# A change to a kernel

A Trainium2 kernel in raw Bass. Each change is traced through the code before it is run; then its result is given, and at the end why.

## The inputs

From the reference program:

~~~python
kernel_name = 'mk_conv_attn_hybrid_d2_conv_nchw128_r4_a0959e'
~~~

The reference program's inputs, by name, type and shape:

~~~text
x: float32 [32, 32, 16, 25]
L0_conv_A_learned: float32 [25, 25]
L0_conv_A_flat: float32 [25, 25]
L0_conv_A_intra: float32 [25, 25]
L0_conv_A_inter: float32 [25, 25]
L0_conv_Wgc: float32 [32, 32]
L0_conv_bn_gc: float32 [4, 32]
L0_conv_Wb1: float32 [8, 32]
L0_conv_bn_b1: float32 [4, 8]
L0_conv_Wt1: float32 [8, 8, 5]
L0_conv_bn_t1: float32 [4, 8]
L0_conv_Wb2: float32 [8, 32]
L0_conv_bn_b2: float32 [4, 8]
L0_conv_Wt2: float32 [8, 8, 5]
L0_conv_bn_t2: float32 [4, 8]
L0_conv_Wb3: float32 [8, 32]
L0_conv_bn_b3: float32 [4, 8]
L0_conv_bn_p3: float32 [4, 8]
L0_conv_Wb4: float32 [8, 32]
L0_conv_bn_b4: float32 [4, 8]
L1_attn_rotation_params: float32 [1024]
L1_attn_entangle_params: float32 [1024]
L1_attn_Wq: float32 [32, 32]
L1_attn_Wk: float32 [32, 32]
L1_attn_Wv: float32 [32, 32]
L1_ffn_W: float32 [32, 32]
L1_ffn_V: float32 [32, 32]
L1_ffn_gamma: float32 [32]
L1_ffn_beta: float32 [32]
~~~

## The kernel

This version passes the check below. Parts that the changes do not touch are left out, as marked.

~~~python
from contextlib import ExitStack
import numpy as np
import concourse.bass as bass
from concourse import mybir
F32 = mybir.dt.float32
BF16 = mybir.dt.bfloat16
I32 = mybir.dt.int32
ALU = mybir.AluOpType
ACT = mybir.ActivationFunctionType
B, C, T, V = 32, 32, 16, 25
N = T * V
NB = 4
G = B // NB
PAIRS = G // 2
P = NB * C
BR, CB, K = 4, C // 4, 5
CH = C // 2
TT, MT = 4, 100
# ... lines 19 to 29 left out
FULL = N // P
TAIL = N - FULL * P
TILES = NB * FULL + 1
UNITS = FULL + 1
PROB = TILES * N
# ... lines 35 to 45 left out
LATE_W = _place(0, ("center", P), ("mean", P), ("wT", P), ("w", P), ("vT", P), ("avg4", P), ("tail_ones", P),
                ("mix", P), ("branch", P), ("taps", 2 * P), ("middle", P), ("rotT", P), ("wqT", P), ("entT", P),
                ("wkT", P), ("wvT", P), ("sel", C))
ALL_W = _place(LATE_W, ("al", MT), ("alT", MT), ("intraT", MT), ("interT", MT), ("flatT", MT), ("ident", P),
               ("bn_g", 3), ("bn_b", 3), ("bn_m", 3), ("bn_v", 3), ("keep", 3), ("pass", 3), ("not_first", 1),
               ("third", 1), ("gamma", 1), ("beta", 1), ("eps", 1), ("ones", C))
def build(nc, x_tok, x, consts, out):
    with ExitStack() as ctx:
        def sb(name, shape, dt=F32):
            return ctx.enter_context(nc.sbuf_tensor(name, shape, dt))
        def sem(name):
            return ctx.enter_context(nc.semaphore(name))
        cst = sb("cst", [P, ALL_W])
        def c_(name, rows=P):
            o, w = COLUMNS[name]
            return cst[0:rows, o:o + w]
        t0 = sb("t0", [P, G, N])
        vst = sb("vst", [P, G, TILES, C])
        vt = sb("vt", [P, G, P])
        kf, qf = (sb(name, [P, G, N]) for name in ("kf", "qf"))
        ek, eq = (sb(name, [P, G, N], BF16) for name in ("ek", "eq"))
        ul = sb("ul", [P, 2, L, G // 2, NC])
        yb = sb("yb", [P, L + 1, G, NC])
        ys, yd = (sb(name, [P, G, NC])[:, :, :] for name in ("ys", "yd"))
        outs = kf
        arena = sb("arena", [P, ARENA])
# ... lines 72 to 77 stand in the diff
        wc = sb("wc", [P, P])
        flag = sb("flag", [1, 1], I32)
        ps = ctx.enter_context(nc.psum_tensor("ps", [P, 8, 512], F32))
        sq = [sb(f"sq{h}", [P, N])[:, :] for h in range(2)]
        aq = prep[:, 0:2 * P].rearrange("p (k n) -> p k n", k=2)
        mlo = prep[0:MT, 2 * P:2 * P + 2 * MT].rearrange("p (k n) -> p k n", k=2)
# ... lines 84 to 101 left out
        rden = piece(N)
        es = piece(N)
        ep = piece(3 * N // 2, BF16).rearrange("p (s n) -> p s n", n=N)
        sqk, sqq = sq, rstd
        assert cut[0] <= ARENA
        prob = [arena[:, o:o + PROB].rearrange("p (k n) -> p k n", k=TILES) for o in (0, at_1)]
        nrm, sq2 = sq
        rs2 = prep[:, 0:N]
        def col(n, w=1, rows=P):
            return small[0:rows, n:n + w]
        rowsum, dmax, dln, dcol = (col(n, 1, MT) for n in range(4))
        bn_ln, bn_r, bn_s, bn_ms, bn_h = (col(4 + 3 * n, 3) for n in range(5))
        bn_s2, bn_h2 = col(19, 3), col(22, 3)
        mv, tot, nvar, lnv, rsv, scl, shf, okc = (
# ... lines 116 to 140 stand in the diff
            sem(n) for n in ("bn_c", "bn_pe", "bn_act", "primed", "cmp_c", "cmp_pe", "flag_ok", "added"))
        start_ok = [sem("start_ok0"), sem("start_ok1")]
        seeded = [sem("seeded0"), sem("seeded1")]
        pre = [sem("pre0"), sem("pre1")]
        y_ok = [sem("y_ok0"), sem("y_ok1")]
        E_LOADS = 2 * 2 * NB
# ... lines 147 to 155 left out
        TAIL_BANK, PV_BANK, SUM_BANK, NORM_BANK = 4, 5, 6, 7
# ... lines 157 to 159 left out
        def step_slot(h, p):
            return ps[:, 4 * h + p // 3, SLOT * (p % 3):SLOT * (p % 3 + 1)]
        def seed_count(sweep, s):
            return s // 3 + 1 + (PLACES // 3 + 1) * sweep - 1 if sweep else (s - SKIP - 1) // 3 + 1
        def y_half(h, s):
# ... lines 165 to 170 stand in the diff
        def at(t, g):
            return t[:, bass.ds(g, 1), :].rearrange("p o n -> p (o n)")
        block = ctx.enter_context(nc.Block())
        @block.sync
        def _(sp):
            sp.dma_start(cst[:, LATE_W:], consts[:, LATE_W:]).then_inc(early_in, 16)
            def load_tokens(i):
                sp.dma_start(xks[0:MT], x_tok[2 * i:2 * i + 2].rearrange("g p n -> p g n")).then_inc(x_tok_in, 16)
            def spread_entropies(i):
                sp.wait_ge(e_ready, i + 1)
                for par in range(2):
                    for n, dst in enumerate((ek, eq)):
                        o = 2 * C * par + C * n
                        for b in range(NB):
                            sp.dma_start(dst[C * b + EP * n:C * b + EP * n + EP, 2 * i + par, :],
                                         ep[o + RB * b:o + RB * b + EP, 2, :]).then_inc(e_in, 16)
# ... lines 187 to 200 stand in the diff
                    for g in range(4 * h, 4 * h + 4, OUT_G):
                        sp.dma_start(out[g:g + OUT_G].rearrange("g p n -> p g n"),
                                     outs[:, g:g + OUT_G, :]).then_inc(out_done, 16)
                sp.wait_ge(out_done, 16 * (G // OUT_G) * sums)
            store_output(1)
            sp.wait_ge(flag_ok, 1)
            with sp.If(sp.value_load(flag[0:1, 0:1], min_val=0, max_val=1) != 0):
                store_output(2)
        @block.gpsimd
        def _(pool):
            fills = [(zp[h][:, o:o + PAD], 0.0) for h in range(2) for o in (0, PAD + N)]
            fills += [(t[:, :, :].rearrange("p g n -> p (g n)").bitcast(F32), TWO_ONES) for t in (ek, eq)]
            fills += [(vst[:, :, :, C - 1:C].rearrange("p g t o -> p (g t o)"), 1.0)]
# ... lines 214 to 218 left out
            pool.wait_ge(early_in, 16)
            def square_parts(i):
                a, b, f = (ep[:, s, :] for s in range(3))
                pool.wait_ge(es_ready, 2 * i + 2)
                if i:
                    pool.wait_ge(e_in, 16 * E_LOADS * i)
                nc.gpsimd.tensor_tensor(a, es, c_("not_first").to_broadcast([P, N]), ALU.mult).then_inc(e_step, 1)
                pool.wait_ge(e_step, 3 * i + 1)
                nc.gpsimd.tensor_tensor(es, es, a, ALU.add).then_inc(e_step, 1)
                pool.wait_ge(e_step, 3 * i + 2)
                nc.gpsimd.tensor_tensor(b, es, c_("third").to_broadcast([P, N]), ALU.mult).then_inc(e_step, 1)
                pool.wait_ge(e_step, 3 * i + 3)
                nc.gpsimd.tensor_tensor(f, es, b, ALU.add).then_inc(e_ready, 1)
            def tail_values(g):
                pool.wait_ge(v_ready, g + 1)
                nc.gpsimd.tensor_tensor(
# ... lines 235 to 241 stand in the diff
        @block.scalar
        def _(act):
            nc.scalar.preload_act_table_set("natural_log_exp_and_others")
            act.wait_ge(early_in, 16)
            nc.scalar.activation(dd, c_("al", MT), ACT.Abs, accum_out=rowsum)
# ... lines 247 to 249 left out
            nc.scalar.activation(bn_r, bn_ln, ACT.Exp, scale=-0.5).then_inc(act_c, 1)
# ... lines 251 to 253 left out
            nc.scalar.activation(dcol, dln, ACT.Exp, scale=-0.5).then_inc(act_c, 1)
            act.wait_ge(bn_ready, 1)
            def y_relu(i):
                for par in range(2):
                    act.wait_ge(mixed, 2 * i + par + 1)
                    nc.scalar.activation(y4[par], ps[:, 2 * par + 1, 0:N], ACT.Relu, bias=bn_h2[:, S_GC:S_GC + 1],
                                         scale=bn_s2[:, S_GC:S_GC + 1]).then_inc(y_ready, 1)
            def z_part(par, lo, hi, f):
                return nc.scalar.activation(zp[par][lo:hi, PAD:PAD + N], ps[lo:hi, 2 * par, 0:N], f,
                                            bias=bn_h2[lo:hi, S_Z:S_Z + 1], scale=bn_s2[lo:hi, S_Z:S_Z + 1])
            def branches(i):
                for par in range(2):
                    act.wait_ge(branched, 2 * i + par + 1)
                    z_part(par, 0, 96, ACT.Relu).then_inc(zp_ready, 1)
                for par in range(2):
                    z_part(par, 96, P, ACT.Identity).then_inc(plain_ready, 1)
            def t_relu(i):
                for par in range(2):
                    g = 2 * i + par
                    act.wait_ge(ts_ready, g + 1)
                    nc.scalar.activation(at(t0, g), ts[par], ACT.Relu,
                                         bias=bn_h2[:, S_POST:S_POST + 1]).then_inc(t0_ready, 1)
            def squares(i):
                for par in range(2):
                    act.wait_ge(centered, 2 * i + par + 1)
                    nc.scalar.activation(sq[par], ps[:, 4 + 2 * par, 0:N], ACT.Square).then_inc(sq_ready, 1)
            def inverse_roots(i):
# ... lines 281 to 284 left out
                for par in range(2):
                    act.wait_ge(ln_ready, 2 * i + par + 1)
                    nc.scalar.activation(rstd[par], rstd[par], ACT.Exp, scale=-0.5).then_inc(rstd_ready, 1)
            def kq_copies(i):
                for par in range(2):
                    g = 2 * i + par
                    act.wait_ge(kq_done, g + 1)
                    for dst, s, n, ready in ((kf, sqk, 4, k1_ready), (qf, sqq, 5, q1_ready)):
                        nc.scalar.copy(dst[:, g, :], ps[:, n + 2 * par, 0:N])
                        nc.scalar.activation(s[par], ps[:, n + 2 * par, 0:N], ACT.Square).then_inc(ready, 1)
            def v_copy(g, bank):
                act.wait_ge(v_done, g + 1)
                nc.scalar.copy(vst[:, g, :, 0:C - 1],
                               ps[:, bank, 0:TILES * C].rearrange("p (t c) -> p t c", c=C)[:, :, 0:C - 1]).then_inc(
                                   v_ready, 1)
            def v_copies(i):
                for par in range(2):
                    v_copy(2 * i + par, 2 * par)
            def e_copy(i, par):
                act.wait_ge(e_done, 2 * i + par + 1)
                if i:
                    act.wait_ge(e_ready, i)
                lo, hi = 2 * C * par, 2 * C * (par + 1)
                nc.scalar.copy(es[lo:hi], ps[lo:hi, 5 + 2 * par, 0:N]).then_inc(es_ready, 1)
# ... lines 309 to 318 stand in the diff
            for i in range(PAIRS - 1):
                squares(i)
                y_relu(i + 1)
                inverse_roots(i)
                branches(i + 1)
                kq_copies(i)
                v_copies(i)
# ... lines 326 to 340 stand in the diff
                    act.wait_ge(centered2, g + 1)
                    nc.scalar.activation(sq2, ps[:, bank, 0:N], ACT.Square).then_inc(sq2_ready, 1)
                elif step == 1:
                    act.wait_ge(var2_done, g + 1)
                    if g > 0:
                        act.wait_ge(u2_ready, g)
                    nc.scalar.activation(rs2, ps[:, bank, 0:N], ACT.Ln, bias=c_("eps")).then_inc(ln2_ready, 1)
                else:
# ... lines 349 to 355 stand in the diff
                nc.scalar.activation(rden, rden, ACT.Exp, scale=-1.0).then_inc(rden_ready, 1)
            def weights(g):
# ... lines 358 to 390 stand in the diff
            last_reciprocals()
            for step in range(1, 3):
                norm2(G - 2, step)
            for step in range(3):
                norm2(G - 1, step, LAST_NORM)
            act.wait_ge(bn_c, 3)
            nc.scalar.activation(lnv, nvar, ACT.Ln, bias=c_("eps"), scale=-1.0).then_inc(bn_act, 1)
            act.wait_ge(bn_act, 1)
            nc.scalar.activation(rsv, lnv, ACT.Exp, scale=-0.5).then_inc(bn_act, 1)
# ... lines 400 to 407 left out
            for h in range(2):
                act.wait_ge(bn_c, 5)
                nc.scalar.activation(y_half(h, SKIP + 1), ul[:, h, SKIP, :, :].rearrange("p g c -> p (g c)"),
                                     ACT.Sigmoid, bias=shf, scale=scl).then_inc(y_ok[h], 1)
# ... lines 412 to 422 left out
        def _(dve):
# ... lines 424 to 428 left out
            dve.wait_ge(early_in, 16)
# ... lines 430 to 432 left out
            link(nc.vector.tensor_scalar(dd, c_("ident", MT)[:, 0:MT], dcol, None, ALU.mult))
            link(nc.vector.tensor_tensor(bn_s, bn_r, c_("bn_g"), ALU.mult))
            link(nc.vector.tensor_tensor(bn_ms, bn_s, c_("bn_m"), ALU.mult))
            link(nc.vector.tensor_tensor(bn_h, c_("bn_b"), bn_ms, ALU.subtract))
            dve.wait_ge(pe_c, 1)
            link(nc.vector.scalar_tensor_tensor(out=ia, in0=ps[0:MT, 2, 0:MT], scalar=dcol,
                                                in1=c_("ident", MT)[:, 0:MT], op0=ALU.mult, op1=ALU.add))
            link(nc.vector.tensor_tensor(bn_h2, bn_h, c_("keep"), ALU.mult))
            link(nc.vector.tensor_tensor(bn_s, bn_s, c_("keep"), ALU.mult))
            link(nc.vector.tensor_tensor(bn_s2, bn_s, c_("pass"), ALU.add))
            dve.sem_inc(bn_ready, 1)
            dve.wait_ge(pe_c, 3)
            nc.vector.tensor_copy(mlo[:, 0, :], ps[0:MT, 2, 0:MT])
# ... lines 446 to 457 stand in the diff
                    dve.wait_ge(v_mixed, 2 * i + par + 1)
                    nc.vector.tensor_copy(y0[par], ps[:, 2 * par, 0:N]).then_inc(y0_ready, 1)
            def tap_inputs(i):
                for par in range(2):
                    g = 2 * i + par
                    z = zp[par]
                    dve.wait_ge(zp_ready, g + 1)
                    nc.vector.tensor_tensor(mx[par][64:96, :], z[64:96, PAD - V:PAD - V + N],
# ... lines 466 to 472 stand in the diff
                    nc.vector.tensor_tensor(mid, mid, mx[par][64:96, :], ALU.max).then_inc(pooled, 1)
            def add_x(i):
                for par in range(2):
                    dve.wait_ge(tapped, 2 * i + par + 1)
                    nc.vector.scalar_tensor_tensor(out=ts[par], in0=ps[:, 2 * par + 1, 0:N],
                                                   scalar=bn_s2[:, S_POST:S_POST + 1], in1=at(t0, 2 * i + par),
                                                   op0=ALU.mult, op1=ALU.add).then_inc(ts_ready, 1)
            def norm(i):
                for par in range(2):
                    g = 2 * i + par
                    dve.wait_ge(rstd_ready, g + 1)
                    nc.vector.tensor_tensor(xl[par], ps[:, 4 + 2 * par, 0:N], rstd[par],
                                            ALU.mult).then_inc(xl_ready, 1)
            y_copy(0)
            dve.wait_ge(pe_c, 6)
            nc.vector.tensor_copy(aq[:, 0, :], ps[:, 6, 0:P])
            nc.vector.tensor_copy(aq[:, 1, :], ps[:, 7, 0:P]).then_inc(prep_done, 1)
            tap_inputs(0)
            dve.wait_ge(wc_done, 1)
# ... lines 492 to 515 stand in the diff
                if g > 0:
                    dve.wait_ge(t1_ready, g)
                nc.vector.tensor_tensor(nrm, ps[:, bank, 0:N], rden, ALU.mult).then_inc(nrm_ready, 1)
            def residual(g):
                dve.wait_ge(nrm_ready, g + 1)
                nc.vector.tensor_tensor(at(t0, g), at(t0, g), nrm, ALU.add).then_inc(t1_ready, 1)
            def project2(g, bank=NORM_BANK):
                dve.wait_ge(wx_done, g + 1)
                dve.wait_ge(rs2_ready, g + 1)
                nc.vector.tensor_tensor(ul[:, g // 4, :, g % 4, :],
                                        ps[:, bank, 0:N].rearrange("p (c s) -> p s c", s=L),
                                        rs2.rearrange("p (c s) -> p s c", s=L), ALU.mult).then_inc(u2_ready, 1)
            def stats(g):
                dve.wait_ge(u2_ready, g + 1)
# ... lines 530 to 542 stand in the diff
            unscaled(G - 1)
            stats(G - 3)
            quotient(G - 1, LAST_W2)
            residual(G - 1)
            for g in range(G - 2, G):
                project2(g, LAST_WX[g])
# ... lines 549 to 552 left out
            dve.wait_ge(stat_ready, G)
            blink(nc.vector.bn_aggr(mv, stat[:, :, :].rearrange("p g s -> p (g s)")))
            blink(nc.vector.scalar_tensor_tensor(out=mv[:, 1:2], in0=mv[:, 0:1], scalar=mv[:, 0:1], in1=mv[:, 1:2],
                                                 op0=ALU.mult, op1=ALU.add))
            nc.vector.memset(yb[:, 0, :, :], 0.0)
            dve.wait_ge(bn_pe, 1)
            nc.vector.tensor_scalar(tot, ps[:, SMALL_BANK, 0:2], -1.0, None, ALU.mult).then_inc(bn_pe, 1)
            dve.wait_ge(bn_pe, 2)
            blink(nc.vector.scalar_tensor_tensor(out=nvar, in0=tot[:, 0:1], scalar=tot[:, 0:1], in1=tot[:, 1:2],
                                                 op0=ALU.mult, op1=ALU.add))
            dve.wait_ge(bn_act, 2)
            blink(nc.vector.tensor_tensor(scl, rsv, c_("gamma"), ALU.mult))
            blink(nc.vector.scalar_tensor_tensor(out=shf, in0=tot[:, 0:1], scalar=scl, in1=c_("beta"),
                                                 op0=ALU.mult, op1=ALU.add))
            def seed(h, sweep, lo, hi):
                o = SLOT * (place(sweep, lo) % 3)
                nc.vector.tensor_scalar(ps[:, 4 * h + place(sweep, lo) // 3, o:o + SLOT * (hi - lo)],
                                        ul[:, h, lo:hi, :, :].rearrange("p s g c -> p (s g c)"),
                                        scl, shf, ALU.mult, ALU.add).then_inc(seeded[h], 1)
# ... lines 572 to 610 left out
            nc.vector.tensor_tensor(yd, yb[:, L, :, :], ys, ALU.subtract).then_inc(cmp_c, 1)
            dve.wait_ge(cmp_c, 2)
            nc.vector.tensor_tensor(ys, yd, yd, ALU.mult).then_inc(cmp_c, 1)
# ... lines 614 to 619 left out
            with dve.If(dve.value_load(flag[0:1, 0:1], min_val=0, max_val=1) != 0):
# ... lines 621 to 628 left out
                dve.wait_ge(out_done, 16 * (G // OUT_G))
                add_residual(2 * L - SKIP + L * (NC - 2))
        @block.tensor
        def _(pe):
            mm_ = nc.tensor.matmul
            def warm():
                mm_(ps[0:PAD, 4, 0:PAD], zp[0][:, 0:PAD], zp[0][:, 0:PAD], start=True, stop=True)
# ... lines 636 to 639 left out
            mm_(ps[0:MT, 2, 0:MT], t2, dd, start=True, stop=True).then_inc(pe_c, 1)
# ... lines 641 to 643 left out
            mm_(ps[0:MT, 2, 0:MT], c_("intraT", MT), ia, start=True, stop=True).then_inc(pe_c, 1)
            mm_(ps[0:MT, 3, 0:MT], c_("interT", MT), ia, start=True, stop=True).then_inc(pe_c, 1)
# ... lines 646 to 648 left out
            mm_(ps[0:MT, 0, 0:MT], c_("flatT", MT), t2, start=True, stop=True).then_inc(pe_c, 1)
# ... lines 650 to 652 left out
            def mix_v(i):
                pe.wait_ge(x_tok_in, 16 * i + 16)
                for par in range(2):
                    if i > 0:
                        pe.wait_ge(plain_ready, 2 * i + par - 1)
                    if i > 1:
                        pe.wait_ge(v_ready, 2 * i + par - 3)
                    for tt in range(TT):
                        for h in range(2):
                            o = P * tt + NB * CH * h
                            last = mm_(ps[NB * CH * h:NB * CH * (h + 1), 2 * par, MT * tt:MT * tt + MT],
                                       xk[par][0:MT, o:o + NB * CH], mlo[:, h, :], start=True, stop=True,
                                       skip_group_check=True)
                    last.then_inc(v_mixed, 1)
            def mix_c(i):
                for par in range(2):
                    pe.wait_ge(y0_ready, 2 * i + par + 1)
                    if i > 0:
                        pe.wait_ge(ts_ready, 2 * i + par - 1)
                    mm_(ps[:, 2 * par + 1, 0:N], c_("mix"), y0[par], start=True, stop=True).then_inc(mixed, 1)
            def branches(i):
                for par in range(2):
                    pe.wait_ge(y_ready, 2 * i + par + 1)
                    mm_(ps[:, 2 * par, 0:N], c_("branch"), y4[par], start=True, stop=True).then_inc(branched, 1)
            def taps(i, pars=(0, 1)):
                for par in pars:
# ... lines 679 to 684 stand in the diff
                    pe.wait_ge(plain_ready, 2 * i + par + 1)
                    mm_(ps[:, 2 * par + 1, 0:N], c_("middle"), zp[par][:, PAD:PAD + N],
                        start=False, stop=True).then_inc(tapped, 1)
            def center(i):
                for par in range(2):
                    g = 2 * i + par
                    pe.wait_ge(t0_ready, g + 1)
                    if i > 0:
                        pe.wait_ge(k1_ready, g - 1)
                    mm_(ps[:, 4 + 2 * par, 0:N], c_("center"), at(t0, g), start=True, stop=True).then_inc(centered, 1)
            def variance(i):
                for par in range(2):
                    g = 2 * i + par
                    pe.wait_ge(sq_ready, g + 1)
                    if i > 0:
                        pe.wait_ge(es_ready, g - 1)
                    mm_(ps[:, 5 + 2 * par, 0:N], c_("mean"), sq[par], start=True, stop=True).then_inc(var_done, 1)
            def project_kq(i):
                for par in range(2):
                    pe.wait_ge(xl_ready, 2 * i + par + 1)
                    mm_(ps[:, 4 + 2 * par, 0:N], aq[:, 1, :], xl[par], start=True, stop=True)
                    mm_(ps[:, 5 + 2 * par, 0:N], aq[:, 0, :], xl[par], start=True, stop=True).then_inc(kq_done, 1)
            def value_products(g, bank):
                for k in range(FULL):
                    mm_(ps[:, bank, P * k:P * k + P], xl[g % 2][:, P * k:P * k + P], c_("ident"),
                        start=True, stop=True, skip_group_check=True)
                for b in range(NB):
                    last = mm_(ps[C * b:C * b + C, bank, P * FULL:P * FULL + C], xl[g % 2][:, N - C:N],
                               c_("ident")[:, C * b:C * b + C], start=True, stop=True, skip_group_check=True)
                last.then_inc(v_done, 1)
# ... lines 715 to 717 left out
            def entropies(i):
                pe.wait_ge(q1_ready, 2 * i + 2)
                for par in range(2):
                    for n, s in enumerate((sqk, sqq)):
                        o = 2 * C * par + C * n
                        last = mm_(ps[o:o + C, 5 + 2 * par, 0:N], c_("sel"), s[par], start=True, stop=True,
                                   skip_group_check=True)
                    last.then_inc(e_done, 1)
            def project_v(i):
                for par in range(2):
                    g = 2 * i + par
                    pe.wait_ge(k1_ready, g + 1)
                    value_products(g, 4 + 2 * par)
                    pe.wait_ge(q1_ready, g + 1)
                    for n, s in enumerate((sqk, sqq)):
                        o = 2 * C * par + C * n
                        last = mm_(ps[o:o + C, 5 + 2 * par, 0:N], c_("sel"), s[par], start=True, stop=True,
                                   skip_group_check=True)
                    last.then_inc(e_done, 1)
            mix_v(0)
            pe.wait_ge(late_in, 16)
            mix_c(0)
# ... lines 740 to 751 stand in the diff
                mix_c(i + 1)
                variance(i)
                branches(i + 1)
                project_kq(i)
                for par in range(2):
                    values_early(i, par)
                    taps(i + 1, (par,))
# ... lines 759 to 770 stand in the diff
                for b in range(NB):
                    r = slice(C * b, C * b + 2 * EP)
# ... lines 773 to 778 stand in the diff
                        skip_group_check=True)
                for b in range(NB):
# ... lines 781 to 787 stand in the diff
                pe.wait_ge(p_ready, UNITS * g + k + 1)
                for b in range(NB):
                    mm_(ps[C * b:C * b + C, PV_BANK, 0:N], vst[:, g, NB * k + b, :], prob[g % 2][:, NB * k + b, :],
                        start=(k == 0), stop=False, skip_group_check=True)
            def tail_products(g):
                pe.wait_ge(vt_ready, g + 1)
                pe.wait_ge(p_ready, UNITS * (g + 1))
                mm_(ps[:, PV_BANK, 0:N], vt[:, g, :], prob[g % 2][:, TILES - 1, :], start=False, stop=True,
# ... lines 796 to 807 stand in the diff
                if g > 0 and bank == NORM_BANK:
                    pe.wait_ge(u2_ready, g)
                mm_(ps[:, bank, 0:N], c_("center"), t0[:, g, :], start=True, stop=True).then_inc(centered2, 1)
            def variance2(g, bank=NORM_BANK):
                pe.wait_ge(sq2_ready, g + 1)
                mm_(ps[:, bank, 0:N], c_("mean"), sq2, start=True, stop=True).then_inc(var2_done, 1)
            def project2(g, bank=NORM_BANK):
                if bank == NORM_BANK:
                    pe.wait_ge(ln2_ready, g + 1)
                mm_(ps[:, bank, 0:N], wc[:, :], t0[:, g, :], start=True, stop=True).then_inc(wx_done, 1)
            center(PAIRS - 1)
            scores(0, 0)
            variance(PAIRS - 1)
            scores(0, 1)
# ... lines 822 to 852 stand in the diff
            products(G - 1, 2)
            tail_products(G - 1)
            center2(G - 2)
            spread_sums(G - 1)
            mix_values(G - 1, LAST_W2)
            variance2(G - 2)
            project2(G - 2, LAST_WX[G - 2])
            center2(G - 1, LAST_NORM)
            variance2(G - 1, LAST_NORM)
            project2(G - 1, LAST_WX[G - 1])
            def prime(bank):
                mm_(ps[:, bank, 0:PRIMED], ek[:, 0, 0:P], ek[:, 0:2, :].rearrange("p b n -> p (b n)")[:, 0:PRIMED],
                    start=True, stop=True).then_inc(primed, 1)
            def fill():
                mm_(ps[:, FILL_BANK, 0:FILL], ek[:, 0, 0:P], ek[:, 0, 0:FILL], start=True, stop=True)
            pe.wait_ge(bn_c, 2)
            mm_(ps[:, SMALL_BANK, 0:2], c_("avg4"), mv, start=True, stop=True).then_inc(bn_pe, 1)
            for bank in PRIME_ORDER:
                prime(bank)
            for _ in range(FILLS_FIRST):
                fill()
            def step(h, sweep, s):
                mm_(step_slot(h, place(sweep, s)), c_("vT"), y_half(h, s), start=False, stop=True,
# ... lines 876 to 893 left out
            mm_(ps[0:1, SMALL_BANK, 0:1], okc, c_("ones")[:, 0:1], start=True, stop=True).then_inc(cmp_pe, 1)
# ... lines 895 to 904 left out
def _constants(i):
# ... lines 906 to 912 left out
    put("ident", np.eye(P, dtype=f))
# ... lines 914 to 964 left out
    put("wvT", _blocks(i["L1_attn_Wv"].T, NB))
# ... lines 966 to 971 left out
def kernel(**inputs):
# ... lines 973 to 980 left out
    args = [nc.dram_tensor(k, a.shape, F32, kind="ExternalInput").ap() for k, a in arrays.items()]
    out = nc.dram_tensor("out", (G, P, N), F32, kind="ExternalOutput").ap()
# ... lines 983 to 985 left out
~~~

## The check

Each version is built for the chip and then run in the instruction-level simulator with its race detector on. The run must end, and the outputs must be finite and agree with the reference within bounds. A version can fail by a data race, a semaphore race, a deadlock, NaN or inf, wrong values, a read of memory that it has not written, or a refusal by the build. The simulator fills memory that was never written with NaN and refuses most reads of bytes that still belong to an earlier tile.

## Change 1, to the kernel above

~~~diff
--- before.py
+++ after.py
@@ -72,6 +72,8 @@
         w2 = sb("w2", [P, P])
         last_row, rest = (sb(name, [P, P]) for name in ("last_row", "rest"))
         us = sb("us", [P, N])
+        sums = sb("sums", [P, N])
+        scaled = nc.dram_tensor("scaled", [G, P, N], F32, kind="Internal").ap()
         prep = sb("prep", [P, 2 * P + 5 * MT])
         small = sb("small", [P, 64])
         stat = sb("stat", [P, G, 6])
@@ -116,25 +118,25 @@
             col(25, 2), col(27, 2), *(col(n) for n in range(29, 35)))
         S_GC, S_Z, S_POST = 0, 1, 2
         plain_ready = sem("plain_ready")
-        early_in, late_in, x_tok_in, x_in, e_in, out_done = (
-            sem(n) for n in ("early_in", "late_in", "x_tok_in", "x_in", "e_in", "out_done"))
+        early_in, late_in, x_tok_in, x_in, e_in, sums_out, sums_in, out_done = (
+            sem(n) for n in ("early_in", "late_in", "x_tok_in", "x_in", "e_in", "sums_out", "sums_in", "out_done"))
         zeroed, abs_done, dve_c, act_c, pe_c, mlo_ready, prep_done, bn_ready, rows_ready, w2_made, w2_ready = (
             sem(n) for n in ("zeroed", "abs_done", "dve_c", "act_c", "pe_c", "mlo_ready", "prep_done", "bn_ready",
                              "rows_ready", "w2_made", "w2_ready"))
-        (v_mixed, y0_ready, mixed, y_ready, branched, zp_ready, mx_ready, u_ready, pooled, tapped, ts_ready,
+        (v_mixed, y0_ready, mixed, y_ready, branched, zp_ready, mx_ready, u_ready, u_pool, pooled, tapped, ts_ready,
          t0_ready) = (
             sem(n) for n in ("v_mixed", "y0_ready", "mixed", "y_ready", "branched", "zp_ready", "mx_ready",
-                             "u_ready", "pooled", "tapped", "ts_ready", "t0_ready"))
+                             "u_ready", "u_pool", "pooled", "tapped", "ts_ready", "t0_ready"))
         (centered, sq_ready, var_done, ln_ready, rstd_ready, xl_ready, kq_done, k1_ready, q1_ready,
-         v_done, v_ready, vt_ready, e_done, es_ready, e_step, e_ready) = (
+         k_squared, q_copied, v_done, v_ready, vt_ready, e_done, es_ready, e_step, e_ready) = (
             sem(n) for n in ("centered", "sq_ready", "var_done", "ln_ready", "rstd_ready", "xl_ready", "kq_done",
-                             "k1_ready", "q1_ready", "v_done", "v_ready", "vt_ready", "e_done", "es_ready", "e_step",
+                             "k1_ready", "q1_ready", "k_squared", "q_copied", "v_done", "v_ready", "vt_ready", "e_done", "es_ready", "e_step",
                              "e_ready"))
-        (s_done, e1_done, p_ready, pv_done, us_ready, spread_done, w2_done, rden_ready, nrm_ready, t1_ready) = (
-            sem(n) for n in ("s_done", "e1_done", "p_ready", "pv_done", "us_ready", "spread_done", "w2_done",
+        (s_done, st_done, e1_done, et_done, p_ready, pv_done, us_ready, spread_done, w2_done, rden_ready, nrm_ready, t1_ready) = (
+            sem(n) for n in ("s_done", "st_done", "e1_done", "et_done", "p_ready", "pv_done", "us_ready", "spread_done", "w2_done",
                              "rden_ready", "nrm_ready", "t1_ready"))
-        wc_done, wc_ready, centered2, sq2_ready, var2_done, ln2_ready, rs2_ready, wx_done, u2_ready, stat_ready = (
-            sem(n) for n in ("wc_done", "wc_ready", "centered2", "sq2_ready", "var2_done", "ln2_ready", "rs2_ready",
+        wc_done, wc_ready, centered2, cen_ready, sq2_ready, var2_done, ln2_ready, rs2_ready, wx_done, u2_ready, stat_ready = (
+            sem(n) for n in ("wc_done", "wc_ready", "centered2", "cen_ready", "sq2_ready", "var2_done", "ln2_ready", "rs2_ready",
                              "wx_done", "u2_ready", "stat_ready"))
         log_ready = sem("log_ready")
         bn_c, bn_pe, bn_act, primed, cmp_c, cmp_pe, flag_ok, added = (
@@ -165,6 +167,7 @@
             return yb[:, s, 4 * h:4 * h + 4, :].rearrange("p g c -> p (g c)")
         def apart(eng):
             eng.wait_ge(early_in, 16)
+        POOL_TAPS = (2, 3)
         def tap_input(par, j, k):
             o = PAD + V * OUTER[k] * (j + 1)
             return tap_in[par][j][C * k:C * k + C, :], zp[par][C * j:C * j + C, o:o + N]
@@ -187,14 +190,22 @@
             load_tokens(0)
             sp.dma_start(cst[:, 0:LATE_W], consts[:, 0:LATE_W]).then_inc(late_in, 16)
             sp.dma_start(t0[:, :, :], x.rearrange("g p n -> p g n")).then_inc(x_in, 16)
-            for i in range(2):
+            for i in range(PAIRS - 1):
                 sp.wait_ge(v_mixed, 2 * i + 2)
                 load_tokens(i + 1)
-            spread_entropies(0)
-            sp.wait_ge(v_mixed, 6)
-            load_tokens(3)
-            for i in range(1, PAIRS):
+            for i in range(PAIRS):
                 spread_entropies(i)
+            def spread_sums(g):
+                sp.wait_ge(us_ready, g + 1)
+                sp.dma_start(scaled[g], us[:, :]).then_inc(sums_out, 16)
+                sp.wait_ge(sums_out, 16 * (g + 1))
+                if g > 0:
+                    sp.wait_ge(rden_ready, g)
+                for b in range(NB):
+                    sp.dma_start(sums[C * b:C * b + C, :],
+                                 scaled[g, C * b + C - 1:C * b + C, :].partition_broadcast(C)).then_inc(sums_in, 16)
+            for g in range(G - 2):
+                spread_sums(g)
             def store_output(sums):
                 for h in range(2):
                     sp.wait_ge(added, LAST_STEP_ADDS * (sums - 1) + L + h)
@@ -235,7 +246,19 @@
                     vt[:, g, :].rearrange("p (b c) -> p b c", b=NB),
                     vst[:, g, TILES - 1:TILES, :].to_broadcast([P, NB, C]),
                     c_("tail_ones").rearrange("p (b c) -> p b c", b=NB), ALU.mult).then_inc(vt_ready, 1)
+            def tap_inputs(i):
+                if i > 1:
+                    pool.wait_ge(e_ready, i - 1)
+                for par in range(2):
+                    pool.wait_ge(zp_ready, 2 * i + par + 1)
+                    for k in POOL_TAPS:
+                        last = nc.gpsimd.tensor_copy(*tap_input(par, 1, k))
+                    last.then_inc(u_pool, 1)
+                pool.wait_ge(u_pool, 2 * i + 2)
+            tap_inputs(0)
             for i in range(PAIRS):
+                if i < PAIRS - 1:
+                    tap_inputs(i + 1)
                 for par in range(2):
                     tail_values(2 * i + par)
                 square_parts(i)
@@ -309,10 +332,13 @@
             def e_copies(i):
                 for par in range(2):
                     e_copy(i, par)
-            def v_and_e(i):
-                for par in range(2):
-                    v_copy(2 * i + par, 4 + 2 * par)
-                    e_copy(i, par)
+            def kq_squares(i):
+                for par in range(2):
+                    g = 2 * i + par
+                    act.wait_ge(kq_done, g + 1)
+                    nc.scalar.activation(sqk[par], ps[:, 4 + 2 * par, 0:N], ACT.Square).then_inc(k_squared, 1)
+                    act.wait_ge(q_copied, par + 1)
+                    nc.scalar.activation(sqq[par], ps[:, 5 + 2 * par, 0:N], ACT.Square).then_inc(q1_ready, 1)
             y_relu(0)
             branches(0)
             t_relu(0)
@@ -326,15 +352,20 @@
                 t_relu(i + 1)
                 e_copies(i)
             def inner(g, q):
-                act.wait_ge(s_done, UNITS * g + q + 1)
-                if q < FULL:
-                    src, dst = ps[:, 0:NB, 0:N], prob[g % 2][:, NB * q:NB * q + NB, :]
-                else:
-                    src, dst = ps[:, TAIL_BANK, 0:N], prob[g % 2][:, TILES - 1, :]
-                nc.scalar.activation(dst, src, ACT.Exp, scale=2.0).then_inc(e1_done, 1)
+                act.wait_ge(s_done, FULL * g + q + 1)
+                nc.scalar.activation(prob[g % 2][:, NB * q:NB * q + NB, :], ps[:, 0:NB, 0:N], ACT.Exp,
+                                     scale=2.0).then_inc(e1_done, 1)
+            def inner_tail(g):
+                act.wait_ge(st_done, g + 1)
+                nc.scalar.activation(prob[g % 2][:, TILES - 1, :], ps[:, TAIL_BANK, 0:N], ACT.Exp,
+                                     scale=2.0).then_inc(et_done, 1)
             def outer(g, q):
-                act.wait_ge(e1_done, UNITS * g + q + 1)
-                p = prob[g % 2][:, NB * q:min(NB * q + NB, TILES), :]
+                act.wait_ge(e1_done, FULL * g + q + 1)
+                p = prob[g % 2][:, NB * q:NB * q + NB, :]
+                nc.scalar.activation(p, p, ACT.Exp).then_inc(p_ready, 1)
+            def outer_tail(g):
+                act.wait_ge(et_done, g + 1)
+                p = prob[g % 2][:, TILES - 1, :]
                 nc.scalar.activation(p, p, ACT.Exp).then_inc(p_ready, 1)
             def norm2(g, step, bank=NORM_BANK):
                 if step == 0:
@@ -349,7 +380,7 @@
                     act.wait_ge(ln2_ready, g + 1)
                     nc.scalar.activation(rs2, rs2, ACT.Exp, scale=-0.5).then_inc(rs2_ready, 1)
             def last_reciprocals():
-                act.wait_ge(spread_done, G)
+                act.wait_ge(spread_done, 2)
                 act.wait_ge(nrm_ready, G - 1)
                 nc.scalar.activation(rden, ps[:, SUM_BANK, 0:N], ACT.Ln).then_inc(log_ready, 1)
                 act.wait_ge(log_ready, 1)
@@ -358,33 +389,30 @@
                 if g > 1:
                     act.wait_ge(pv_done, g - 1)
                 inner(g, 0)
+                inner_tail(g - 1)
+                outer(g - 1, 2)
+                outer_tail(g - 1)
                 if g > 2:
                     norm2(g - 3, 1)
-                outer(g - 1, 2)
-                if g > 2:
                     norm2(g - 3, 2)
                 inner(g, 1)
-                outer(g - 1, 3)
                 outer(g, 0)
                 inner(g, 2)
                 outer(g, 1)
-                if g > 1:
-                    norm2(g - 2, 0)
-                inner(g, 3)
             squares(PAIRS - 1)
             inner(0, 0)
             inverse_roots(PAIRS - 1)
             inner(0, 1)
             outer(0, 0)
-            kq_copies(PAIRS - 1)
+            kq_squares(PAIRS - 1)
             inner(0, 2)
             outer(0, 1)
-            v_and_e(PAIRS - 1)
-            inner(0, 3)
+            e_copies(PAIRS - 1)
             for g in range(1, G):
                 weights(g)
+            inner_tail(G - 1)
             outer(G - 1, 2)
-            outer(G - 1, 3)
+            outer_tail(G - 1)
             for step in range(1, 3):
                 norm2(G - 3, step)
             norm2(G - 2, 0)
@@ -446,12 +474,6 @@
             link(nc.vector.tensor_copy(t2, ps[0:MT, 3, 0:MT]))
             dve.wait_ge(pe_c, 4)
             nc.vector.tensor_copy(mlo[:, 1, :], ps[0:MT, 0, 0:MT]).then_inc(mlo_ready, 1)
-            nc.vector.tensor_copy(
-                last_row[:, :].rearrange("p (b c) -> p b c", b=NB),
-                c_("ident").rearrange("p (b c) -> p b c", b=NB)[:, :, C - 1:C].to_broadcast([P, NB, C])).then_inc(
-                    rows_ready, 1)
-            dve.wait_ge(rows_ready, 1)
-            nc.vector.tensor_tensor(rest[:, :], c_("ident"), last_row[:, :], ALU.subtract).then_inc(rows_ready, 1)
             dve.wait_ge(zeroed, 4)
             def y_copy(i):
                 for par in range(2):
@@ -466,7 +488,8 @@
                                             z[64:96, PAD + V:PAD + V + N], ALU.max).then_inc(mx_ready, 1)
                     for j in range(2):
                         for k in range(len(OUTER)):
-                            last = nc.vector.tensor_copy(*tap_input(par, j, k))
+                            if j == 0 or k not in POOL_TAPS:
+                                last = nc.vector.tensor_copy(*tap_input(par, j, k))
                         last.then_inc(u_ready, 1)
                     dve.wait_ge(mx_ready, g + 1)
                     mid = z[64:96, PAD:PAD + N]
@@ -492,24 +515,53 @@
             nc.vector.tensor_copy(wc[:, :], ps[:, 5, 0:P]).then_inc(wc_ready, 1)
             dve.wait_ge(x_in, 16)
             add_x(0)
-            dve.wait_ge(w2_made, 1)
-            nc.vector.tensor_copy(w2[:, :], ps[:, 4, 0:P]).then_inc(w2_ready, 1)
+            nc.vector.tensor_copy(
+                last_row[:, :].rearrange("p (b c) -> p b c", b=NB),
+                c_("ident").rearrange("p (b c) -> p b c", b=NB)[:, :, C - 1:C].to_broadcast([P, NB, C])).then_inc(
+                    rows_ready, 1)
+            dve.wait_ge(rows_ready, 1)
+            nc.vector.tensor_tensor(rest[:, :], c_("ident"), last_row[:, :], ALU.subtract).then_inc(rows_ready, 1)
             for i in range(PAIRS - 1):
                 y_copy(i + 1)
                 norm(i)
                 tap_inputs(i + 1)
                 add_x(i + 1)
             norm(PAIRS - 1)
+            for par in range(2):
+                dve.wait_ge(kq_done, G - 1 + par)
+                nc.vector.tensor_copy(qf[:, G - 2 + par, :], ps[:, 5 + 2 * par, 0:N]).then_inc(q_copied, 1)
+                dve.wait_ge(k_squared, par + 1)
+                nc.vector.tensor_copy(kf[:, G - 2 + par, :], ps[:, 4 + 2 * par, 0:N]).then_inc(k1_ready, 1)
+            for par in range(2):
+                dve.wait_ge(v_done, G - 1 + par)
+                nc.vector.tensor_copy(vst[:, G - 2 + par, :, 0:C - 1],
+                                      ps[:, 4 + 2 * par, 0:TILES * C].rearrange("p (t c) -> p t c", c=C)[
+                                          :, :, 0:C - 1]).then_inc(v_ready, 1)
+            dve.wait_ge(w2_made, 1)
+            nc.vector.tensor_copy(w2[:, :], ps[:, SUM_BANK, 0:P]).then_inc(w2_ready, 1)
             def unscaled(g):
                 dve.wait_ge(pv_done, g + 1)
                 if g > 0:
                     dve.wait_ge(w2_done, g)
+                    if g < G - 1:
+                        dve.wait_ge(sums_out, 16 * g)
                 nc.vector.tensor_copy(us[:, :], ps[:, PV_BANK, 0:N]).then_inc(us_ready, 1)
             def reciprocals(g):
-                dve.wait_ge(spread_done, g + 1)
                 if g > 0:
                     dve.wait_ge(nrm_ready, g)
-                nc.vector.reciprocal(rden, ps[:, SUM_BANK, 0:N]).then_inc(rden_ready, 1)
+                if g < G - 2:
+                    dve.wait_ge(sums_in, 16 * NB * (g + 1))
+                    nc.vector.reciprocal(rden, sums[:, :]).then_inc(rden_ready, 1)
+                else:
+                    dve.wait_ge(spread_done, 1)
+                    nc.vector.reciprocal(rden, ps[:, SUM_BANK, 0:N]).then_inc(rden_ready, 1)
+            def squares2(g):
+                dve.wait_ge(centered2, g + 1)
+                if g > 0:
+                    dve.wait_ge(var2_done, g)
+                nc.vector.tensor_copy(sq2, ps[:, NORM_BANK, 0:N]).then_inc(cen_ready, 1)
+                dve.wait_ge(cen_ready, g + 1)
+                nc.vector.tensor_tensor(sq2, sq2, sq2, ALU.mult).then_inc(sq2_ready, 1)
             def quotient(g, bank=SUM_BANK):
                 dve.wait_ge(w2_done, g + 1)
                 dve.wait_ge(rden_ready, g + 1)
@@ -530,13 +582,16 @@
                 nc.vector.bn_stats(stat[:, g, :], ul[:, g // 4, :, g % 4, :]).then_inc(stat_ready, 1)
             for g in range(1, G):
                 if g > 1:
+                    reciprocals(g - 2)
                     quotient(g - 2)
                     residual(g - 2)
                 if g > 2:
                     project2(g - 3)
                     stats(g - 3)
                 unscaled(g - 1)
-                reciprocals(g - 1)
+                if g > 1:
+                    squares2(g - 2)
+            reciprocals(G - 2)
             quotient(G - 2)
             residual(G - 2)
             project2(G - 3)
@@ -679,6 +734,8 @@
                     o = COLUMNS["taps"][0]
                     for j in range(2):
                         pe.wait_ge(u_ready, 2 * (2 * i + par) + j + 1)
+                        if j:
+                            pe.wait_ge(u_pool, 2 * i + par + 1)
                         mm_(ps[:, 2 * par + 1, 0:N], cst[:, o + P * j:o + P * j + P], tap_in[par][j],
                             start=(j == 0), stop=False)
                     pe.wait_ge(pooled, 2 * i + par + 1)
@@ -740,12 +797,9 @@
             mm_(ps[:, 6, 0:P], c_("rotT"), c_("wqT"), start=True, stop=True).then_inc(pe_c, 1)
             mm_(ps[:, 7, 0:P], c_("entT"), c_("wkT"), start=True, stop=True).then_inc(pe_c, 1)
             mm_(ps[:, 5, 0:P], c_("center"), c_("wT"), start=True, stop=True).then_inc(wc_done, 1)
-            pe.wait_ge(rows_ready, 2)
-            mm_(ps[:, 4, 0:P], rest[:, :], c_("wvT"), start=True, stop=True).then_inc(w2_made, 1)
             branches(0)
             pe.wait_ge(prep_done, 1)
             taps(0)
-            pe.wait_ge(w2_ready, 1)
             for i in range(PAIRS - 1):
                 mix_v(i + 1)
                 center(i)
@@ -759,12 +813,11 @@
                 entropies(i)
             def scores(g, q):
                 if q == 0:
+                    pe.wait_ge(k1_ready, g + 1)
                     pe.wait_ge(q1_ready, g + 1)
                     pe.wait_ge(e_in, 16 * E_LOADS * (g // 2 + 1))
-                    if g > 0:
-                        pe.wait_ge(e1_done, UNITS * (g - 1) + FULL)
-                else:
-                    pe.wait_ge(e1_done, UNITS * g + q)
+                if FULL * g + q:
+                    pe.wait_ge(e1_done, FULL * g + q)
                 for b in range(NB):
                     mm_(ps[:, b, 0:N], kf[C * b:C * b + C, g, P * q:P * q + P], qf[C * b:C * b + C, g, :],
                         start=True, stop=False)
@@ -773,6 +826,8 @@
                     last = mm_(ps[:, b, 0:N], ek[r, g, P * q:P * q + P], eq[r, g, :], start=False, stop=True)
                 last.then_inc(s_done, 1)
             def tail_scores(g):
+                if g > 0:
+                    pe.wait_ge(et_done, g)
                 for b in range(NB):
                     o = slice(C * b, C * b + C)
                     mm_(ps[o, TAIL_BANK, 0:N], kf[o, g, N - C:N], qf[o, g, :], start=True, stop=False,
@@ -781,7 +836,7 @@
                     r = slice(C * b, C * b + 2 * EP)
                     last = mm_(ps[C * b:C * b + C, TAIL_BANK, 0:N], ek[r, g, N - C:N], eq[r, g, :], start=False,
                                stop=True, skip_group_check=True)
-                last.then_inc(s_done, 1)
+                last.then_inc(st_done, 1)
             def products(g, k):
                 if k == 0 and g > 0:
                     pe.wait_ge(us_ready, g)
@@ -796,12 +851,16 @@
                     skip_group_check=True).then_inc(pv_done, 1)
             def spread_sums(g):
                 pe.wait_ge(us_ready, g + 1)
-                if g > 0:
-                    pe.wait_ge(nrm_ready, g)
+                pe.wait_ge(nrm_ready, g)
                 mm_(ps[:, SUM_BANK, 0:N], last_row[:, :], us[:, :], start=True, stop=True).then_inc(spread_done, 1)
             def mix_values(g, bank=SUM_BANK):
-                if bank == SUM_BANK:
+                if g == 0:
+                    pe.wait_ge(w2_ready, 1)
+                elif g == G - 2:
                     pe.wait_ge(rden_ready, g + 1)
+                elif bank == SUM_BANK:
+                    pe.wait_ge(nrm_ready, g)
+                pe.wait_ge(us_ready, g + 1)
                 mm_(ps[:, bank, 0:N], w2[:, :], us[:, :], start=True, stop=True).then_inc(w2_done, 1)
             def center2(g, bank=NORM_BANK):
                 pe.wait_ge(t1_ready, g + 1)
@@ -822,31 +881,35 @@
             project_kq(PAIRS - 1)
             scores(0, 2)
             project_v(PAIRS - 1)
+            scores(1, 0)
             pe.wait_ge(v_ready, G)
             tail_scores(0)
-            scores(1, 0)
             pe.wait_ge(es_ready, G)
+            pe.wait_ge(rows_ready, 2)
+            mm_(ps[:, SUM_BANK, 0:P], rest[:, :], c_("wvT"), start=True, stop=True).then_inc(w2_made, 1)
             products(0, 0)
             pe.wait_ge(wc_ready, 1)
             for g in range(1, G):
                 scores(g, 1)
+                if g > 2:
+                    variance2(g - 3)
                 products(g - 1, 1)
                 if g > 1:
                     mix_values(g - 2)
                 if g > 2:
                     project2(g - 3)
                 scores(g, 2)
-                tail_scores(g)
                 products(g - 1, 2)
                 tail_products(g - 1)
+                if g < G - 1:
+                    scores(g + 1, 0)
+                tail_scores(g)
+                if g == G - 1:
+                    spread_sums(g - 1)
                 if g > 1:
                     center2(g - 2)
-                if g < G - 1:
-                    scores(g + 1, 0)
-                spread_sums(g - 1)
                 products(g, 0)
-                if g > 1:
-                    variance2(g - 2)
+            variance2(G - 3)
             products(G - 1, 1)
             mix_values(G - 2)
             project2(G - 3)
~~~

### Trace

1. Hunks. Constants: G=8, PAIRS=4, N=400, FULL=3, UNITS=4; TAIL, PV, SUM, NORM banks are 4, 5, 6, 7.
- New SBUF `sums` [128,400] (1600 bytes per partition) and DRAM `scaled` [8,128,400].
- Eight new semaphores; `POOL_TAPS = (2, 3)`.
- SP: all token loads before `spread_entropies`; new `spread_sums` (us → scaled → sums) for g=0..5.
- Pool: `tap_inputs` writes `tap_in[par][1]` rows 64:128 and raises `u_pool`.
- ACT: `kq_squares` on banks 4..7; tail split onto `st_done`/`et_done`; `spread_done` wait 2; `weights` reordered; `norm2(g-2, 0)` dropped.
- DVE: `last_row`/`rest` and the `w2` copy moved (now bank 6); last pair's q, k, v copies; `reciprocals` from `sums`; `squares2`.
- PE: `u_pool` wait; `w2` matmul moved, early `w2_ready` wait removed; new `scores`, `tail_scores`, `mix_values` waits; loop reordered.

2. SP order. Can the later `spread_entropies(0)` block? It now follows `v_mixed` 6, from `mix_v(2)`, which needs `x_tok_in` 48, `plain_ready` 4 and `v_ready` 2. None needs `e_in`. The first `e_in` waiter is `square_parts(1)` at 256; `tap_inputs(3)` follows it and feeds `taps(3)`, a PE trip later than `mix_v(2)`. No cycle forms.

3. Pool taps. Source is `zp[par][32:64]`, shifted into the pads; DVE's in-place max writes rows 64:96, so the rows differ. Are the pads written first? `zp_ready` 1 descends from `branched`, `y_ready`, `mixed`, `y0_ready`, and `y_copy(0)` follows `dve.wait_ge(zeroed, 4)`; the pads are the first four fills (the increment lines are left out). Is `tap_in` overwritten under PE? `zp_ready` for pair i+1 needs `branches(i+1)`, issued after `taps(i)`, and the Trainium skill, "TensorE: Matmul & The Clock Gate", states matmuls finish in program order. ACT's next write of `zp` follows the same `branched`, after `taps(i)` waited `u_pool` 2i+2. Both operands are SBUF, which GpSimd may touch. On a GpSimd copy from rows 32:64 to 64:96, the Trainium skill does not say; the point stays open.

4. Removed early block. The `w2_ready` wait had kept `variance(0)`'s bank 5 write behind DVE's `wc` copy. Now `variance(0)` waits `sq_ready` 1 ← `centered` 1 ← `t0_ready` 1 ← `ts_ready` 1, raised by `add_x(0)`. That instruction follows the `wc` copy on VectorE's queue, which the Trainium skill, "PSUM — Partial Sum Buffer", calls strict FIFO. Banks 6 and 7 remain under `prep_done`. The moved `last_row` copy reads `ident`, loaded under `early_in`, and `rest` waits `rows_ready` 1.

5. Last pair (g=6,7). Do ACT and DVE share a bank? For par 0, after `kq_done` 7, ACT squares bank 4 while DVE copies bank 5; DVE reads bank 4 after `k_squared` 1, ACT reads bank 5 after `q_copied` 1. Par 1 repeats this on banks 6 and 7. `k1_ready` gets 1..6 from ACT and 7, 8 from DVE, each behind `k_squared`, which ACT raises after its own six. `v_ready` 7, 8 follow `v_done` 7, 8, which follow `k1_ready` 7, 8, hence ACT's six. `project_v` overwrites bank 4 after `k1_ready` 7 (both readers finished) and bank 5 after `q1_ready` 7, which lies behind `q_copied`. `scores(6,0)` waits `k1_ready` 7 and `q1_ready` 7, covering `kf` and `qf`.

6. `w2`. The matmul into bank 6 follows `pe.wait_ge(v_ready, G)`, the last DVE read of that bank, and `rows_ready` 2. `mix_values(0)` reads `w2` and rewrites bank 6 only after `w2_ready` 1.

7. Scores. `s_done` and `e1_done` advance 3 per group. `scores(0,1)` waits 1, `scores(1,0)` waits 3 (`inner(0,2)`), `scores(3,1)` waits 10 (`inner(3,0)`), `scores(7,2)` waits 23. `tail_scores(0)` writes bank 4 after `v_ready` 8; `tail_scores(g)` waits `et_done` g from `inner_tail(g-1)` in `weights(g)`, whose `st_done` g came one PE trip earlier. `p_ready` runs (0,0), (0,1), (0,2), tail 0, (1,0), still 4 per group, so `tail_products(7)` meets 32. `inner_tail(g-1)` overwrites the tail tile of group g-3, already covered by `pv_done` g-1.

8. DRAM round trip. The Trainium skill, "DMA: Bandwidth & Descriptors", warns that one queue does not order a dependent DMA, and that in-flight DMAs on one semaphore can fill each other's count. The read-back waits `sums_out` 16(g+1) with one store in flight. `reciprocals(g)` waits 64(g+1): 64 for g=0, 384 for g=5, the full count of four loads. The next four are issued only after `rden_ready` g, which also protects `sums`. `unscaled(g)` waits `sums_out` 16g for g=1..6 (96 after six stores); `unscaled(7)` is covered by `w2_done` 7. Values: `last_row` selected row 32b+31 of `us` for block b, and `scaled[g, C*b+C-1]` is that row. A repeating source is permitted by that page; the shape `partition_broadcast` returns cannot be read from the printed lines.

9. Bank 6 later. `mix_values(1..5)` wait `nrm_ready` g, the previous `quotient`'s read. `spread_sums(6)` waits `nrm_ready` 6, gives `spread_done` 1, and `reciprocals(6)` reads it; `mix_values(6)` waits `rden_ready` 7. `spread_sums(7)` waits `nrm_ready` 7 and gives 2, matching `last_reciprocals`. `rden_ready` totals seven from DVE and one from ACT, the last behind `nrm_ready` 7.

10. `squares2`. It reads bank 7 after `centered2` g+1; ACT's earlier Ln read ended before `center2` passed `u2_ready` g. The in-place multiply waits `cen_ready`; `sq2` reuse waits `var2_done` g. `sq2_ready` gets 1..6 from DVE; ACT's 7 needs `center2(6)`, issued after `variance2(5)` consumed 6.

11. Cycle test at g=3. PE `variance2(0)` needs `squares2(0)`, in DVE trip 2, after `center2(0)` and `unscaled(1)`, both fed by PE trip 2. `mix_values(1)` needs `nrm_ready` 1 and `us_ready` 2, also trip 2. `project2(0)` needs `ln2_ready` 1, from `norm2(0,1)` after `var2_done` 1. `scores(3,2)` needs `inner(3,1)`, next on ACT. `center2(1)` needs `t1_ready` 2 and `u2_ready` 1, both early in DVE trip 3. At the end, `variance2(5)` takes `squares2(5)`, `mix_values(6)` takes `reciprocals(6)`, and `center2(6)` takes `u2_ready` 6. Every wait is met by earlier work.

12. Weighing. No unordered access, ambiguous count or cycle turned up; 91 printed semaphores sit under the 256 on the core, of which some are reserved. The riskiest new access is the read-back of `scaled`, closed by `sp.wait_ge(sums_out, 16 * (g + 1))`, with `sp.wait_ge(rden_ready, g)` guarding `sums`. What remains is the builder's handling of the partition-shifting GpSimd copy and the broadcast DMA, which the printed lines do not settle. The version is expected to pass.

Verdict before the run: it passes the check (chance of passing: 70 in 100).

### Result

The version passed the check.

## Why change 1 passed

A near version failed with a data race:

~~~text
RaceCondition: Serialization hazard (Pool instruction with Q7 core 0 reading SBUF partitions 32-47 then Pool instruction with Q7 core 2 reading SBUF partitions 32-47): the earlier instruction is Pool instruction #19 and engine Pool is only synchronized with Pool instructions through #15 when the current instruction issues; two Q7 cores both reading, or both writing, the same 16 SBUF partitions at the same time can corrupt data and hang the Pool engine (seen on trn2 hardware). Make the Pool engine wait for the earlier instruction's completion before it issues the current one.
Earlier instruction:
[cut]
~~~

From that version to this one:

~~~diff
--- before.py
+++ after.py
@@ -248,4 +248,6 @@
                     c_("tail_ones").rearrange("p (b c) -> p b c", b=NB), ALU.mult).then_inc(vt_ready, 1)
             def tap_inputs(i):
+                if i > 1:
+                    pool.wait_ge(e_ready, i - 1)
                 for par in range(2):
                     pool.wait_ge(zp_ready, 2 * i + par + 1)
@@ -253,4 +255,5 @@
                         last = nc.gpsimd.tensor_copy(*tap_input(par, 1, k))
                     last.then_inc(u_pool, 1)
+                pool.wait_ge(u_pool, 2 * i + 2)
             tap_inputs(0)
             for i in range(PAIRS):
~~~

The weak place is the Pool queue around the new `tap_inputs`. The rule comes from the message: two Q7 cores must not both read, or both write, the same 16 partitions at once. The Trainium skill, "GPSIMD Engine Reference", adds that consecutive Pool instructions are no barrier between cores.

The copies read `zp[par][32:64]`. Cores count from the operand's start partition, so core 0 reads 32-47. `tail_values` and `square_parts` start at partition 0, where core 2 reads 32-47.

In the near version the pair is likely a copy of `tap_inputs(1)` (#19) and `tail_values(0)`. The order Pool had learned came through `zp_ready` 3 and 4, from `branches(1)`, issued after `taps(0)` waited for `u_pool` 2; the wait for `v_ready` 1 adds nothing, since PE raises `v_done` 1 before `taps(1)`. That covers `tap_inputs(0)` only. The gap from #15 to #19 fits the four copies of one call.

`pool.wait_ge(u_pool, 2 * i + 2)` (2, 4, 6, 8) holds Pool until all copies of the call have finished. `pool.wait_ge(e_ready, i - 1)` closes the reverse order: `tap_inputs(2)` and `tap_inputs(3)` wait for 1 and 2, the last instruction of `square_parts(0)` and `square_parts(1)`. A version lacking only that wait: not run. The printed Pool compute lines before the change have no operand starting at partition 32. The hazard is real on trn2; a chip run of this version: not run.

The trace in hindsight. The outcome was reached without the deciding reason. Step 8 has one index off by one: the four loads after those that `reciprocals(g)` reads belong to `spread_sums(g + 1)` and wait for `rden_ready` g+1, not g; its conclusion that `sums` is protected stands. Steps 5 to 11 closed the bank, count and cycle risks. Step 3 checked the Pool copies against PE, ACT and DVE, never against `tail_values` and `square_parts`, and did not quote `pool.wait_ge(u_pool, 2 * i + 2)` or `pool.wait_ge(e_ready, i - 1)`. Step 12 therefore named the read-back of `scaled` as riskiest and missed the core hazard. Step 3 rested on the left-out `zeroed` increments; step 8 left the shape of `partition_broadcast` open. The pass settles that the build accepts the partition-shifting copy and the broadcast DMA, with correct simulated values; it settles nothing about the chip.

To carry over. When a change adds a GpSimd instruction whose operand starts at another partition than its neighbours' on the Pool queue, work out which Q7 core touches each 16 partitions, counting from the operand's start. Then look for a wait on completion both before and after it.
